# A change to a kernel

A Trainium2 kernel in raw Bass. Each change is traced through the code before it is run; then its result is given, and at the end why.

## The inputs

From the reference program:

~~~python
kernel_name = 'mk_gnn_preln_d1_gnn_r8_f48694'
_drawn_inputs = setup_inputs
def setup_inputs(seed: int=0):
    np.random.seed(seed)
    _w = jnp.asarray
    def _rec_inputs():
        import jax
        import jax.numpy as jnp
        _gk = jax.random.key(seed)
        x = -0.0003713 + 1 * jax.random.normal(jax.random.fold_in(_gk, 1), (12500, 128), jnp.float32)
        src = jax.random.randint(jax.random.fold_in(_gk, 2), (200000,), 0, 12500, jnp.int32)
        dst = jax.random.randint(jax.random.fold_in(_gk, 3), (200000,), 0, 12500, jnp.int32)
        _o = jnp.argsort(dst, stable=True)
        src = src[_o]
        dst = dst[_o]
        edge_attr_48 = -4.21973e-05 + 0.999841 * jax.random.normal(jax.random.fold_in(_gk, 11), (200000, 48), jnp.float32)
        return (x, src, dst, edge_attr_48)
    x, src, dst, edge_attr_48 = _rec_inputs()
    def _L0_gnn_setup():
        import jax, jax.numpy as jnp
        import numpy as np
        N_NODES = 12500
        N_EDGES = 200000
        NODE_DIM = 128
        EDGE_DIM = 48
        HID = 256
        OUT_DIM = 128
        IN_DIM = NODE_DIM + EDGE_DIM
        key = jax.random.key(seed)
        ks = jax.random.split(key, 10)
        def glorot(k, fan_in, fan_out):
            s = (6.0 / (fan_in + fan_out)) ** 0.5
            return jax.random.uniform(k, (fan_in, fan_out), jnp.float32, -s, s)
        return {'x': jax.random.normal(ks[0], (N_NODES, NODE_DIM), jnp.float32), 'edge_attr': jax.random.normal(ks[1], (N_EDGES, EDGE_DIM), jnp.float32), 'edge_index': jax.random.randint(ks[2], (2, N_EDGES), 0, N_NODES, jnp.int64), 'W1': glorot(ks[3], IN_DIM, HID), 'b1': jnp.zeros((HID,), jnp.float32), 'W2': glorot(ks[4], HID, HID), 'b2': jnp.zeros((HID,), jnp.float32), 'W3': glorot(ks[5], HID, OUT_DIM), 'b3': jnp.zeros((OUT_DIM,), jnp.float32)}
    _L0_gnn_all = _L0_gnn_setup()
    _L0_gnn_in = {k: v for k, v in _L0_gnn_all.items() if k in ('W1', 'b1', 'W2', 'b2', 'W3', 'b3')}
    del _L0_gnn_all
    return {'x': x, 'src': src, 'dst': dst, 'edge_attr_48': edge_attr_48, 'L0_gnn_W1': _L0_gnn_in['W1'], 'L0_gnn_b1': _L0_gnn_in['b1'], 'L0_gnn_W2': _L0_gnn_in['W2'], 'L0_gnn_b2': _L0_gnn_in['b2'], 'L0_gnn_W3': _L0_gnn_in['W3'], 'L0_gnn_b3': _L0_gnn_in['b3']}
def setup_inputs(seed=0):
    import zlib
    import numpy as np
    out = dict(_drawn_inputs(seed))
    spreads = {'L0_gnn_b1': (0.0, 0.273), 'L0_gnn_b2': (0.0, 0.1), 'L0_gnn_b3': (0.0, 0.1)}
    factors = {}
    for name, (base, spread) in spreads.items():
        noise = np.random.default_rng([zlib.crc32(name.encode()), seed]).standard_normal(out[name].shape)
        drawn = base * np.exp(spread * noise) if base else spread * noise
        out[name] = jnp.asarray(drawn.astype(out[name].dtype))
    for name, factor in factors.items():
        out[name] = (out[name] * factor).astype(out[name].dtype)
    return out
~~~

## The kernel

This version passes the check below. Parts that the changes do not touch are left out, as marked.

~~~python
from contextlib import ExitStack
import concourse.bass as bass
from concourse import mybir
ALU = mybir.AluOpType
ACT = mybir.ActivationFunctionType
AX = mybir.AxisListType
F32 = mybir.dt.float32
F32R = mybir.dt.float32r
I32 = mybir.dt.int32
def gnn_kernel(nc, x, dst, edge_attr, W1, b1, W2, b2, W3, b3, out):
    N, D = x.shape
    E, ED = edge_attr.shape
    HID = W1.shape[1]
    P = 128
    M = HID // P
    EPS = 1e-5
    PER = 4
    GROUP = P * PER
    NG = -(-E // GROUP)
    TAIL_P = (E - (NG - 1) * GROUP) // PER
    NPG = GROUP * N // E
    GPT = 14
    HALF = GPT // 2
    TILE = NPG * GPT
    TP = TILE // PER
    NT = -(-N // TILE)
    LAST_P = (N - (NT - 1) * TILE) // PER
    BANK = 512
    OVER = BANK - TILE
    WINDOW = 42
    REACH = (WINDOW - 1) / 2
    EARLY = 3
    SLACK = EARLY * NPG
    ROWS = 4
    FULL_ROWS = NG // P
    LAST_G = NG - FULL_ROWS * P
    FAR = float(1 << 20)
# ... lines 38 to 47 stand in the diff
        n = min(HALF, NG - g0)
        return n, min(n, NG - 1 - g0)
    def nodes_p(t):
        return LAST_P if isinstance(t, int) and t == NT - 1 else TP
    with ExitStack() as ctx:
        def sb(name, shape, dt=F32):
            return ctx.enter_context(nc.sbuf_tensor(name, shape, dt))
        def ps(name, shape, dt=F32):
            return ctx.enter_context(nc.psum_tensor(name, shape, dt))
        def sem(name):
            return ctx.enter_context(nc.semaphore(name))
        w1x_hi = sb("w1x_hi", [D, HID], F32R)
        w1x_lo = sb("w1x_lo", [D, HID], F32R)
        w1e_hi = sb("w1e_hi", [ROW2 + ED, HID], F32R)
        w1e_lo = sb("w1e_lo", [ROW2 + ED, HID], F32R)
        w2_hi = sb("w2_hi", [P, M, HID], F32R)
        w2_lo = sb("w2_lo", [P, M, HID], F32R)
# ... lines 65 to 68 left out
        zeros = sb("zeros", [P, 1])
        silu_try = sb("silu_try", [P, 1])
        ident = sb("ident", [P, P])
# ... lines 72 to 79 left out
        first_i = sb("first_i", [P, ROWS], I32)
        g = {n: sb("g_" + n, [P, ROWS]) for n in (
            "base", "middle", "minus_middle", "centre", "tilet", "tile", "tile_half", "pair", "parity",
# ... lines 83 to 85 left out
        rel = sb("rel", [P, NG, PER])
        offset_row = sb("offset_row", [1, ROWS * P], I32)
# ... lines 88 to 96 stand in the diff
        stats = sb("stats", [P, PER, 6])
        meanvar = sb("meanvar", [P, 2, PER, 2])
# ... lines 99 to 103 left out
        hT_hi = sb("hT_hi", [D, TILE], F32R)
        hT_lo = sb("hT_lo", [D, TILE], F32R)
        agg = sb("agg", [ED, TILE])
        agg_hilo = sb("agg_hilo", [ROW2 + ED, TILE], F32R)
        h = sb("h", [P, 2 * M, TILE])
        h1, h2 = h[:, 0:M], h[:, M:2 * M]
        h1_hi = sb("h1_hi", [P, M, TILE], F32R)
        h1_lo = sb("h1_lo", [P, M, TILE], F32R)
# ... lines 112 to 114 left out
        w2_in = load_w[:, 0:M * HID].rearrange("p (m n) -> p m n", m=M)
        w1x_in = load_w[:, M * HID:(M + 1) * HID]
        w1e_in = load_w[0:ROW2 + ED, (M + 1) * HID:(M + 2) * HID]
        gen_rel = h[:, :, :].rearrange("p m n -> p (m n)")[:, 0:NG * PER].rearrange(
            "p (g j) -> p g j", j=PER)
        tile_cols = xn[:, 1].rearrange("p q d -> p (q d)")[:, 0:TILE]
        tile_i = resid[:, 1].rearrange("p q d -> p (q d)")[:, 0:TILE].bitcast(I32)
        gen_raw = resid[:, 0].rearrange("p q d -> p (q d)")[:, 0:PER * ED].rearrange("p (j d) -> p j d", j=PER)
# ... lines 123 to 133 stand in the diff
        s_dst0 = sem("first_dst_rows_loaded")
        s_dst = sem("dst_loaded")
        s_pool_const = sem("pool_const")
        s_pool_zero = sem("pool_zero")
        s_idx = sem("index_step")
        s_small0 = sem("first_offsets_placed")
# ... lines 140 to 142 left out
        s_smallT = sem("small_transposed")
        s_off = sem("offsets_ready")
        s_relrow = sem("rel_rows_ready")
        s_relT = sem("rel_transposed")
        s_rel = sem("rel_ready")
# ... lines 148 to 153 left out
        s_carry0 = sem("carry_zeroed")
        s_carry0_act = sem("carry_zeroed_by_act")
# ... lines 156 to 162 stand in the diff
        s_agg_hi = sem("agg_hi_ready")
        s_agg_lo = sem("agg_lo_ready")
# ... lines 165 to 168 left out
        s_stats = sem("stats_ready")
# ... lines 170 to 180 left out
        s_h1 = sem("h1_ready")
        s_h1_hi = sem("h1_hi_ready")
        s_h1_lo = sem("h1_lo_ready")
        s_z2 = sem("z2_ready")
        s_h2 = sem("h2_ready")
# ... lines 186 to 189 left out
        def wait(eng, s, count):
            if isinstance(count, int) and count <= 0:
                return
            eng.wait_ge(s, count)
# ... lines 194 to 208 left out
        def has(i, lag, count):
            return not isinstance(i, int) or 0 <= i - lag < count
        def slot_turn(i, parity):
            return (i - parity) // 2 + 1
        @block.sync
        def _(sp):
            rows = dst[0:FULL_ROWS * P * GROUP].rearrange("(c r e) -> r c e", r=P, e=GROUP)
# ... lines 216 to 218 left out
            def load_edges(i, parity, half):
                n, full = groups_of(i, half)
                slot = 2 * parity + half
                wait(sp, s_summed, 2 * (i - 2) + half + 1)
                e0 = (i * GPT + half * HALF) * GROUP
                sp.dma_start(raw[:, slot, 0:full].rearrange("p g j d -> p g (j d)"),
                             edge_attr[bass.ds(e0, full * GROUP), :].rearrange(
                                 "(g p j) d -> p g (j d)", p=P, j=PER)).then_inc(s_edges[slot], 16)
                if full < n:
                    sp.dma_start(raw[0:TAIL_P, slot, full].rearrange("p j d -> p (j d)"),
                                 edge_attr[E - TAIL_P * PER:E, :].rearrange(
                                     "(p j) d -> p (j d)", j=PER)).then_inc(s_edges[slot], 16)
            def load_x(t, parity):
                wait(sp, s_plain, t - 1)
# ... lines 233 to 242 left out
            sp.dma_start(first_i[:, 0:FULL_ROWS], rows[:, :, 0], allow_slow_non_contiguous=True).then_inc(s_first, 16)
            sp.dma_start(dst_rows[:, 0, :], rows[:, 0, :]).then_inc(s_dst0, 16)
# ... lines 245 to 249 left out
            sp.dma_start(dst_rows[:, 1:FULL_ROWS, :], rows[:, 1:FULL_ROWS, :]).then_inc(s_dst, 16)
            sp.dma_start(dst_rows[0:LAST_G - 1, FULL_ROWS, :], last_rows).then_inc(s_dst, 16)
# ... lines 252 to 257 left out
            load_edges(1, 1, 0)
            sp.dma_start(w2_in, W2.rearrange("(m p) n -> p m n", p=P)).then_inc(s_weights, 16)
            sp.dma_start(w1x_in, W1[0:D, :]).then_inc(s_weights, 16)
            for a in (0, ROW2):
                sp.dma_start(w1e_in[a:a + ED, :], W1[D:D + ED, :]).then_inc(s_weights, 16)
            load_edges(1, 1, 1)
            sp.dma_start(b1c[:, :], b1.rearrange("(m p) -> p m", p=P), allow_slow_non_contiguous=True).then_inc(s_const, 16)
            sp.dma_start(b2c[:, :], b2.rearrange("(m p) -> p m", p=P), allow_slow_non_contiguous=True).then_inc(s_const, 16)
# ... lines 266 to 273 stand in the diff
                                 edge_attr[bass.ds(gr * GROUP, rows * PER), :].rearrange(
                                     "(p j) d -> p (j d)", j=PER)).then_inc(s_gen_raw, 16)
# ... lines 276 to 278 left out
                    load(gr, P)
                sp.wait_ge(s_gen_sum, (NG - 1) * NT)
# ... lines 281 to 292 stand in the diff
            sp.wait_ge(s_stored[0], 16 * (NT // 2))
            sp.wait_ge(s_stored[1], 16 * (NT // 2 + 1))
        WEIGHTS, CONSTS = 16 * 4, 16 * 4
        @block.gpsimd
        def _(pool):
            pool.iota(window_i[:, :], pattern=[[1, WINDOW]], base=0, channel_multiplier=0).then_inc(s_pool_const, 1)
            pool.iota(centre_i[:, :], pattern=[[NPG * P, ROWS]], base=0,
                      channel_multiplier=NPG).then_inc(s_pool_const, 1)
            pool.memset(zeros[:, :], 0.0).then_inc(s_pool_const, 1)
            pool.memset(ones, 1.0).then_inc(s_pool_const, 1)
            pool.wait_ge(s_pool_const, 4)
            pool.affine_select(out=ident[:, :], in_=ones, compare_op=ALU.is_equal, fill=0.0, base=0,
# ... lines 305 to 316 stand in the diff
                pool.wait_ge(s_eps, i + 1)
                wait(pool, s_xn, i - 1)
                wait(pool, s_nmr, i - 1)
                pool.tensor_tensor(rstd[0:np_, parity], vareps[0:np_, :], minus_half[0:np_, :],
                                   ALU.pow).then_inc(s_rstd, 1)
            def step(i, parity):
                if has(i, 0, NT):
# ... lines 324 to 329 stand in the diff
            def clear_bank(k):
                act.activation(agg_ps[0:ED, k, :], zeros[0:ED, :].broadcast_to([ED, BANK]),
                               ACT.Copy).then_inc(s_clear, 1)
            act.wait_ge(s_pool_const, 3)
            act.activation(silu_try[:, :], zeros[:, :], ACT.Silu)
            def clear_carry(k):
                a, b = ACT_ZEROS[k:k + 2]
                act.activation(agg_carry[:, a:b], zeros[0:ED, :].broadcast_to([ED, b - a]),
                               ACT.Copy).then_inc(s_carry0_act, 1)
# ... lines 339 to 353 stand in the diff
            act.activation(w2_hi[:, :, :].rearrange("p m n -> p (m n)"), w2_in.rearrange("p m n -> p (m n)"),
                           ACT.Copy).then_inc(s_w_hi, 1)
            act.activation(w1x_hi[:, :], w1x_in, ACT.Copy).then_inc(s_w_hi, 1)
            act.wait_ge(s_pool_zero, 3)
            for a in (0, ROW2):
                act.activation(w1e_hi[a:a + ED, :], w1e_in[a:a + ED, :], ACT.Copy).then_inc(s_w_hi, 1)
            def normalize(i, parity):
                np_ = nodes_p(i)
                act.wait_ge(s_x[parity], 16 * slot_turn(i, parity) + (16 if np_ != TP else 0))
                act.wait_ge(s_nmr, i + 1)
                wait(act, s_tp, i - 1)
                wait(act, s_plain, i - 1)
                for q in range(PER):
                    ln = act.activation(xn[0:np_, parity, q, :], x_t[0:np_, parity, q, :], ACT.Identity,
                                        bias=nmr[0:np_, parity, q:q + 1], scale=rstd[0:np_, parity, q:q + 1])
                ln.then_inc(s_xn, 1)
            def relu(t):
                n = PER * nodes_p(t)
                act.wait_ge(s_tp, t + 1)
                wait(act, s_z1, M * t)
                act.activation(hT_hi[:, 0:n], tp[:, 0:n], ACT.Relu).then_inc(s_hT, 1)
            def split_agg(t):
                n = PER * nodes_p(t)
                act.wait_ge(s_agg, t + 1)
                wait(act, s_z1, M * t)
                act.activation(agg_hilo[0:ED, 0:n], agg[:, 0:n], ACT.Copy).then_inc(s_agg_hi, 1)
            def activate2(t):
                n = PER * nodes_p(t)
# ... lines 382 to 395 stand in the diff
                    act.activation(h1_hi[:, m, 0:n], h1[:, m, 0:n], ACT.Copy).then_inc(s_h1_hi, 1)
            def step(i, parity):
# ... lines 398 to 415 stand in the diff
        def _(dve):
            links = [0]
# ... lines 418 to 422 left out
            link(*[dve.memset(tile[:, :], 0) for tile in (g["base"], farthest)])
            dve.wait_ge(s_pool_const, 2)
# ... lines 425 to 431 left out
            link(dve.tensor_scalar(g["pair"][:, :], g["tile_half"][:, :], MAGIC, -MAGIC, ALU.add, ALU.add),
                 dve.tensor_tensor(g["in_tile"][:, :], g["centre"][:, :], g["begin"][:, :], ALU.subtract))
            link(dve.scalar_tensor_tensor(g["parity"][:, :], g["pair"][:, :], -2.0, g["tile"][:, :],
                                          ALU.mult, ALU.add))
# ... lines 436 to 443 left out
            link(*[dve.tensor_copy(g["base"][0:r, c], first_i[0:r, c]) for r, c in row_sets])
# ... lines 445 to 456 left out
                 dve.scalar_tensor_tensor(g["before"][:, :], g["place"][:, :], 0.0, g["if_before"][:, :],
                                          ALU.is_lt, ALU.mult),
# ... lines 459 to 470 left out
            dve.scalar_tensor_tensor(g["placed"][:, 0:1], g["moved3"][:, 0:1], g["valid"][:, 0:1],
                                     g["at_centre"][:, 0:1], ALU.mult, ALU.add).then_inc(s_small0, 1)
# ... lines 473 to 475 left out
            def load_stats(i, parity):
                np_ = nodes_p(i)
                dve.wait_ge(s_x[parity], 16 * slot_turn(i, parity) + (16 if np_ != TP else 0))
                wait(dve, s_eps, i)
                wait(dve, s_nmr, i - 1)
                for q in range(PER):
                    st = dve.bn_stats(stats[0:np_, q, :], x_t[0:np_, parity, q, :])
                st.then_inc(s_stats, 1)
            def aggregate_stats(i, parity):
                np_ = nodes_p(i)
                for q in range(PER):
                    mv = dve.bn_aggr(meanvar[0:np_, parity, q, :], stats[0:np_, q, :])
                mv.then_inc(s_mv, 1)
                dve.wait_ge(s_mv, i + 1)
                wait(dve, s_rstd, i)
                dve.tensor_scalar(vareps[0:np_, :], meanvar[0:np_, parity, :, 1], EPS, None,
                                  ALU.add).then_inc(s_eps, 1)
            def shift_of_norm(i, parity):
                np_ = nodes_p(i)
                dve.wait_ge(s_rstd, i + 1)
                wait(dve, s_xn, i - 1)
                dve.scalar_tensor_tensor(nmr[0:np_, parity], meanvar[0:np_, parity, :, 0], -1.0,
                                         rstd[0:np_, parity], ALU.mult, ALU.mult).then_inc(s_nmr, 1)
            def onehot_of(i, parity, half):
                n, _ = groups_of(i, half)
                slot = 2 * parity + half
                cols = rel[:, :, :].rearrange("p g j -> p (g j)")[
# ... lines 503 to 506 left out
            def make_onehot(i, parity, half):
                wait(dve, s_summed, 2 * (i - 2) + half + 1)
                onehot_of(i, parity, half).then_inc(s_onehot, 1)
            def weights_lo():
                dve.wait_ge(s_w_hi, 4)
                dve.wait_ge(s_pool_zero, 4)
                for lo, whole, hi in (
                        (w2_lo[:, :, :].rearrange("p m n -> p (m n)"), w2_in.rearrange("p m n -> p (m n)"),
                         w2_hi[:, :, :].rearrange("p m n -> p (m n)")),
                        (w1x_lo[:, :], w1x_in, w1x_hi[:, :]),
                        (w1e_lo[0:ED, :], w1e_in[0:ED, :], w1e_hi[0:ED, :])):
                    dve.tensor_tensor(lo, whole, hi.bitcast(F32), ALU.subtract).then_inc(s_w_lo, 1)
            dve.wait_ge(s_small0T, 1)
            dve.tensor_copy(offset_row[:, 0:P], z3[0:1, 0, :]).then_inc(s_off0, 1)
            dve.wait_ge(s_rel, 1)
            make_onehot(0, 0, 0)
            make_onehot(0, 0, 1)
# ... lines 524 to 548 stand in the diff
                    chain[0] += 1
                    ins.then_inc(s_gen_chain, 1)
                    dve.wait_ge(s_gen_chain, chain[0])
                def turn(rounds, into, shift, sign):
                    for c in range(ROWS):
                        r = P if c < FULL_ROWS else LAST_G
                        dve.tensor_scalar(rel_rows[0:r, c, :], dst_rows[0:r, c, :], shift[0:r, c:c + 1], None,
                                          sign).then_inc(s_gen_rows, 1)
                    dve.wait_ge(s_gen_relT, ROWS * (rounds + 1))
# ... lines 558 to 564 stand in the diff
                step_of(dve.scalar_tensor_tensor(g["shift"][:, :], g["invalid"][:, :], FAR, g["middle"][:, :],
                                                 ALU.mult, ALU.add))
                dve.wait_ge(s_pool_zero, 4)
                step_of(dve.tensor_copy(tile_cols, tile_i))
# ... lines 569 to 577 stand in the diff
                        "p g j -> p (g j)")).then_inc(s_gen_chain, 1)
                    with dve.Fori(0, NT) as n:
# ... lines 580 to 589 left out
                        dve.tensor_scalar(gen_cols[:, :], gen_cols[:, :], -float(TILE), None,
                                          ALU.add).then_inc(s_gen_chain, 1)
                    dve.wait_ge(s_gen_chain, gr * (2 * NT + 1) + 2 * NT + 1 + before)
                with dve.Fori(0, NG) as gr:
                    group(gr)
            where_invalid(dve, mybir.EngineType.DVE, general_path)
# ... lines 596 to 602 stand in the diff
                dve.wait_ge(s_carry0_act, len(ACT_ZEROS) - 1)
                wait(dve, s_carried, t)
                wait(dve, s_agg_lo, t)
                dve.tensor_tensor(agg[:, 0:n], agg_ps[0:ED, parity, 0:n],
                                  agg_carry[:, bass.ds(t * TILE, n)], ALU.add).then_inc(s_agg, 1)
                if has(t, 0, NT - 1):
                    over = agg_carry[:, bass.ds((t + 1) * TILE, OVER)]
                    dve.tensor_tensor(over, agg_ps[0:ED, parity, TILE:BANK], over,
                                      ALU.add).then_inc(s_carried, 1)
            def agg_lo(t):
                n = PER * nodes_p(t)
                dve.wait_ge(s_agg_hi, t + 1)
                dve.tensor_tensor(agg_hilo[ROW2:ROW2 + ED, 0:n], agg[:, 0:n], agg_hilo[0:ED, 0:n].bitcast(F32),
                                  ALU.subtract).then_inc(s_agg_lo, 1)
            def relu_lo(t):
                n = PER * nodes_p(t)
                dve.wait_ge(s_hT, t + 1)
                wait(dve, s_z1, M * t)
                dve.scalar_tensor_tensor(hT_lo[:, 0:n], tp[:, 0:n], 0.0, hT_hi[:, 0:n].bitcast(F32),
                                         ALU.max, ALU.subtract).then_inc(s_hT_lo, 1)
            def h1_lo_part(t, m):
                n = PER * nodes_p(t)
                dve.wait_ge(s_h1_hi, M * t + m + 1)
                wait(dve, s_z2, M * t)
                dve.tensor_tensor(h1_lo[:, m, 0:n], h1[:, m, 0:n], h1_hi[:, m, 0:n].bitcast(F32),
                                  ALU.subtract).then_inc(s_h1_lo, 1)
            def add_x(t, parity):
                np_ = nodes_p(t)
                dve.wait_ge(s_xn, t + 1)
                wait(dve, s_out, t - 1)
# ... lines 633 to 636 left out
            def add_b3(t, parity):
# ... lines 638 to 641 left out
                dve.tensor_tensor(resid[0:np_, parity], resid[0:np_, parity],
                                  b3r[0:np_, :].unsqueeze(1).broadcast_to([np_, PER, D]),
                                  ALU.add).then_inc(s_resid, 1)
            def finish(t, parity):
# ... lines 646 to 648 left out
                wait(dve, s_stored[parity], 16 * (slot_turn(t, parity) - 1))
# ... lines 650 to 679 stand in the diff
        @block.tensor
        def _(pe):
            pe.wait_ge(s_pool_const, 6)
            n_groups = [P] * FULL_ROWS + [LAST_G]
            def turn_rows(c):
# ... lines 685 to 691 stand in the diff
            for _ in range(WARM0):
                pe.matmul(tp[:, 0:P], ident[:, :], ident[:, :], start=True, stop=True)
            pe.wait_ge(s_small0, 1)
# ... lines 695 to 711 stand in the diff
                def group(gr, rows):
                    with pe.Fori(0, NT) as n:
                        pe.wait_ge(s_gen_raw, (gr + 1) * 16)
                        pe.wait_ge(s_gen_onehot, gr * NT + n + 1)
                        for j in range(PER):
                            mm = pe.matmul(z3[0:ED, :, :].rearrange("p q d -> p (q d)")[:, 0:TILE],
                                           gen_raw[0:rows, j, :], gen_onehot[0:rows, j, :],
                                           start=(j == 0), stop=(j == PER - 1))
                        mm.then_inc(s_gen_sum, 1)
# ... lines 721 to 759 stand in the diff
                wait(pe, s_hT_lo, t)
                for q in range(PER):
                    tr = pe.transpose(tp[:, q * np_:(q + 1) * np_], xn[0:np_, parity, q, :],
                                      ident[0:np_, 0:np_])
                tr.then_inc(s_tp, 1)
# ... lines 765 to 771 stand in the diff
                    pe.wait_ge(s_weights, WEIGHTS)
# ... lines 773 to 801 stand in the diff
                np_ = nodes_p(t)
                wait(pe, s_out, t)
                pe.wait_ge(s_h2, M * t + M)
                for q in range(PER):
                    for k in range(M):
                        mm = pe.matmul(z3[0:np_, q, :], h2[:, k, q * np_:(q + 1) * np_],
                                       w3[:, k, :], start=(k == 0), stop=(k == M - 1))
                mm.then_inc(s_z3, 1)
            def step(i, parity):
                if has(i, 1, NT):
# ... lines 812 to 845 stand in the diff
    import numpy as _np
# ... lines 847 to 859 left out
~~~

## The check

Each version is built for the chip and then run in the instruction-level simulator with its race detector on. The run must end, and the outputs must be finite and agree with the reference within bounds. A version can fail by a data race, a semaphore race, a deadlock, NaN or inf, wrong values, a read of memory that it has not written, or a refusal by the build. The simulator fills memory that was never written with NaN and refuses most reads of bytes that still belong to an earlier tile.

## Change 1, to the kernel above

~~~diff
--- before.py
+++ after.py
@@ -38,10 +38,11 @@
     ROW2 = 64
     MAGIC = 1.5 * 2.0 ** 23
     assert N * GROUP == NPG * E and E % PER == 0 and N % PER == 0
-    assert (2 * HALF - EARLY) * PER * WINDOW >= PER * TILE
+    PAIRS = GPT // 2
+    STAGED = PAIRS * WINDOW
     assert WINDOW <= OVER and FULL_ROWS == ROWS - 1
-    LOOP_FIRST, LOOP_END = 4, 24
-    WARM0, WARM1, WARM2 = 10, 6, 4
+    LOOP_FIRST, LOOP_END = 4, 22
+    WARM0, WARM1 = 10, 6
     STEPS = NT + 2
     def groups_of(i, half):
         g0 = i * GPT + half * HALF if isinstance(i, int) else 0
@@ -88,9 +89,10 @@
         any_invalid = sb("any_invalid", [1, 1], I32)
         raw = sb("raw", [P, 4, HALF, PER, ED])
         onehot = sb("onehot", [P, 4, HALF * PER, WINDOW])
+        staged = sb("staged", [ROW2 + ED, 2, PAIRS, WINDOW])
         agg_carry = sb("agg_carry", [ED, NT * TILE + OVER])
-        POOL_ZEROS = 5 * TILE
-        ACT_ZEROS = (POOL_ZEROS, 10 * TILE, 15 * TILE, 21 * TILE, NT * TILE + OVER)
+        POOL_ZEROS = 2 * TILE
+        ACT_ZEROS = (POOL_ZEROS, 14 * TILE, 25 * TILE, NT * TILE + OVER)
         gen_onehot = onehot[:, 2:4].rearrange("p s e w -> p (s e w)")[:, 0:PER * TILE].rearrange(
             "p (j n) -> p j n", j=PER)
         x_t = sb("x_t", [P, 2, PER, D])
@@ -123,11 +125,14 @@
         gen_cols = sb("gen_cols", [P, PER])
         agg_ps = ps("agg_ps", [P, 2, BANK])
         tp = ps("tp", [P, BANK])
-        z1 = ps("z1", [P, M, BANK])
-        z2 = ps("z2", [P, M, BANK])
+        stage = ps("stage", [P, BANK])
+        z = ps("z", [P, M, BANK])
         z3 = ps("z3", [P, PER, D])
-        row_banks = (z1[:, 0, :], z1[:, 1, :], z2[:, 0, :], z2[:, 1, :])
-        invalid_sum = z2[0:1, 1, 500:502]
+        row_banks = (z[:, 0, :], z[:, 1, :], z3[:, :, :].rearrange("p q d -> p (q d)"), tp)
+        gen_row_banks = row_banks[0:FULL_ROWS] + (stage,)
+        invalid_sum = z[0:1, 1, 500:502]
+        def rows_turned(c, banks=row_banks):
+            return banks[c][:, 0:PER * (P if c < FULL_ROWS else LAST_G)].rearrange("p (j r) -> p j r", j=PER)
         s_weights = sem("weights_loaded")
         s_const = sem("const_loaded")
         s_first = sem("first_dst_loaded")
@@ -156,7 +161,9 @@
         s_edges = [sem(f"edges_loaded{k}") for k in range(4)]
         s_onehot = sem("onehot_ready")
         s_summed = sem("half_summed")
-        s_summed_part = sem("part_of_half_summed")
+        s_stage_clear = sem("stage_clear")
+        s_staged = sem("sums_staged")
+        s_placed = sem("batch_placed")
         s_closed = sem("bank_closed")
         s_clear = sem("bank_clear")
         s_agg = sem("agg_ready")
@@ -266,8 +273,9 @@
             sp.dma_start(b3r[:, :], b3.rearrange("(r n) -> r n", r=1).broadcast_to([P, D])).then_inc(s_const, 16)
             sp.dma_start(w3[:, :, :], W3.rearrange("(m p) n -> p m n", p=P)).then_inc(s_const, 16)
             load_x(1, 1)
-            for half in range(2):
-                load_edges(2, 0, half)
+            for t in (2, 3):
+                for half in range(2):
+                    load_edges(t, t % 2, half)
             def general_loads():
                 def load(gr, rows):
                     sp.dma_start(gen_raw[0:rows].rearrange("p j d -> p (j d)"),
@@ -281,12 +289,12 @@
                 load(NG - 1, TAIL_P)
             where_invalid(sp, mybir.EngineType.SP, general_loads)
             def step(i, parity):
-                if has(i, -2, NT):
-                    load_edges(i + 2, parity, 0)
+                if has(i, -3, NT):
+                    load_edges(i + 3, 1 - parity, 0)
                 if has(i, -1, NT):
                     load_x(i + 1, 1 - parity)
-                if has(i, -2, NT):
-                    load_edges(i + 2, parity, 1)
+                if has(i, -3, NT):
+                    load_edges(i + 3, 1 - parity, 1)
                 if has(i, 2, NT):
                     store(i - 2, parity)
             pipeline(sp, step)
@@ -305,12 +313,9 @@
                                pattern=[[-1, P]], channel_multiplier=1).then_inc(s_pool_const, 1)
             pool.memset(one[:, :], 1.0).then_inc(s_pool_const, 1)
             pool.memset(minus_half[:, :], -0.5).then_inc(s_pool_const, 1)
-            pool.wait_ge(s_pool_const, 5)
-            pool.wait_ge(s_small0, 1)
             pool.memset(agg_hilo[:, :].bitcast(F32), 0.0).then_inc(s_pool_zero, 1)
             pool.memset(w1e_hi[:, :].bitcast(F32), 0.0).then_inc(s_pool_zero, 1)
             pool.memset(w1e_lo[:, :].bitcast(F32), 0.0).then_inc(s_pool_zero, 1)
-            pool.iota(tile_i[:, :], pattern=[[1, TILE]], base=0, channel_multiplier=0).then_inc(s_pool_zero, 1)
             pool.memset(agg_carry[:, 0:POOL_ZEROS], 0.0).then_inc(s_carry0, 1)
             def rstd_of(i, parity):
                 np_ = nodes_p(i)
@@ -324,6 +329,7 @@
                     rstd_of(i, parity)
             pool.wait_ge(s_pool_const, 7)
             rstd_of(0, 0)
+            pool.iota(tile_i[:, :], pattern=[[1, TILE]], base=0, channel_multiplier=0).then_inc(s_pool_zero, 1)
             pipeline(pool, step)
         @block.scalar
         def _(act):
@@ -339,15 +345,21 @@
             def rel_of(c):
                 n = P if c < FULL_ROWS else LAST_G
                 act.wait_ge(s_relT, c + 1)
-                act.activation(rel[:, c * P:c * P + n, :],
-                               row_banks[c].rearrange("p (j r) -> p r j", j=PER)[:, 0:n, :],
+                act.activation(rel[:, c * P:c * P + n, :], rows_turned(c).rearrange("p j r -> p r j"),
                                ACT.Copy).then_inc(s_rel, 1)
+            def stage_sums(t, parity):
+                act.wait_ge(s_summed, 2 * t + 2)
+                if not isinstance(t, int) or t > 1:
+                    act.wait_ge(s_placed, t)
+                act.activation(staged[:, parity].rearrange("d k w -> d (k w)"), stage[0:ROW2 + ED, 0:STAGED],
+                               ACT.Copy).then_inc(s_staged, 1)
+            act.activation(stage[:, :], zeros[:, :].broadcast_to([P, BANK]), ACT.Copy).then_inc(s_stage_clear, 1)
             for k in range(2):
                 clear_bank(k)
             clear_carry(0)
             rel_of(0)
+            stage_sums(0, 0)
             clear_carry(1)
-            clear_carry(2)
             for c in range(1, ROWS):
                 rel_of(c)
             act.wait_ge(s_weights, WEIGHTS)
@@ -382,14 +394,14 @@
                 for m in range(M):
                     act.wait_ge(s_z2, M * t + m + 1)
                     wait(act, s_z3, t)
-                    act.activation(h2[:, m, 0:n], z2[:, m, 0:n], ACT.Silu,
+                    act.activation(h2[:, m, 0:n], z[:, m, 0:n], ACT.Silu,
                                    bias=b2c[:, m:m + 1]).then_inc(s_h2, 1)
             def activate1(t):
                 n = PER * nodes_p(t)
                 for m in range(M):
                     act.wait_ge(s_z1, M * t + m + 1)
                     wait(act, s_h1_lo, M * (t - 1) + m + 1)
-                    act.activation(h1[:, m, 0:n], z1[:, m, 0:n], ACT.Silu,
+                    act.activation(h1[:, m, 0:n], z[:, m, 0:n], ACT.Silu,
                                    bias=b1c[:, m:m + 1]).then_inc(s_h1, 1)
                     act.wait_ge(s_h1, M * t + m + 1)
                     wait(act, s_z2, M * t)
@@ -398,18 +410,21 @@
                 if has(i, 1, NT):
                     relu(i - 1)
                 if isinstance(i, int) and i == 1:
-                    clear_carry(3)
+                    clear_carry(2)
+                if has(i, 1, NT):
+                    split_agg(i - 1)
                 if has(i, 1, NT - 2):
                     act.wait_ge(s_carried, i)
                     clear_bank(1 - parity)
-                if has(i, 1, NT):
-                    split_agg(i - 1)
-                if has(i, 0, NT):
-                    normalize(i, parity)
                 if has(i, 2, NT):
                     activate2(i - 2)
                 if has(i, 1, NT):
                     activate1(i - 1)
+                if has(i, 0, NT):
+                    normalize(i, parity)
+                if has(i, -1, NT):
+                    stage_sums(i + 1, 1 - parity)
+            stage_sums(1, 1)
             normalize(0, 0)
             pipeline(act, step)
         @block.vector
@@ -524,25 +539,27 @@
             dve.wait_ge(s_dst, 64)
             for c in range(1, ROWS):
                 rows_of(c)
-            make_onehot(1, 1, 0)
-            load_stats(0, 0)
-            dve.wait_ge(s_stats, 1)
-            aggregate_stats(0, 0)
-            make_onehot(1, 1, 1)
             dve.wait_ge(s_relrow, ROWS)
             link(reduce_of(P, slice(1, FULL_ROWS)), reduce_of(LAST_G, slice(FULL_ROWS, ROWS)))
-            shift_of_norm(0, 0)
             link(dve.scalar_tensor_tensor(g["valid"][:, 1:ROWS], farthest[:, 1:ROWS], REACH, g["ok3"][:, 1:ROWS],
                                           ALU.is_le, ALU.mult))
             link(dve.tensor_tensor(g["chosen"][:, 1:ROWS], g["moved3"][:, 1:ROWS], g["valid"][:, 1:ROWS], ALU.mult),
                  dve.tensor_scalar(g["invalid"][:, :], g["valid"][:, :], -1.0, 1.0, ALU.mult, ALU.add))
             dve.tensor_tensor(g["placed"][:, 1:ROWS], g["chosen"][:, 1:ROWS], g["at_centre"][:, 1:ROWS],
                               ALU.add).then_inc(s_small, 1)
-            weights_lo()
+            make_onehot(1, 1, 0)
+            load_stats(0, 0)
+            dve.wait_ge(s_stats, 1)
+            aggregate_stats(0, 0)
+            make_onehot(1, 1, 1)
+            shift_of_norm(0, 0)
             dve.wait_ge(s_smallT, 1)
             dve.tensor_copy(offset_row[:, P:], z3[0:1, 1:ROWS, :].rearrange("p q d -> p (q d)"))
             dve.tensor_reduce(any_invalid[:, :], invalid_sum, AX.X, ALU.max).then_inc(s_off, 1)
+            weights_lo()
             dve.wait_ge(s_rel, ROWS)
+            for half in range(2):
+                make_onehot(2, 0, half)
             def general_path():
                 chain = [0]
                 def step_of(ins):
@@ -558,7 +575,7 @@
                     for c in range(ROWS):
                         r = P if c < FULL_ROWS else LAST_G
                         ins = dve.tensor_copy(into[:, c * P:c * P + r, :],
-                                              row_banks[c].rearrange("p (j r) -> p r j", j=PER)[:, 0:r, :])
+                                              rows_turned(c, gen_row_banks).rearrange("p j r -> p r j"))
                     step_of(ins)
                 dve.wait_ge(s_relT, ROWS)
                 step_of(dve.tensor_scalar(g["ok1"][:, :], g["valid"][:, :], FAR, None, ALU.mult))
@@ -569,9 +586,9 @@
                 dve.wait_ge(s_carry0, 1)
                 dve.wait_ge(s_carry0_act, len(ACT_ZEROS) - 1)
                 turn(0, gen_rel, g["ok1"], ALU.add)
-                dve.wait_ge(s_onehot, 4)
+                dve.wait_ge(s_onehot, 6)
                 turn(1, rel, g["shift"], ALU.subtract)
-                dve.wait_ge(s_summed_part, 1)
+                dve.wait_ge(s_summed, 4)
                 before = chain[0]
                 def group(gr):
                     dve.tensor_copy(gen_cols[:, :], gen_rel[:, bass.ds(gr, 1), :].rearrange(
@@ -596,7 +613,7 @@
             def carry_over(t, parity):
                 n = PER * nodes_p(t)
                 if isinstance(t, int) and t == NT - 1:
-                    dve.wait_ge(s_summed, 2 * NT)
+                    dve.wait_ge(s_placed, NT)
                 else:
                     dve.wait_ge(s_closed, t + 1)
                 dve.wait_ge(s_carry0, 1)
@@ -650,30 +667,28 @@
                 dve.tensor_tensor(out_t[0:np_, parity], z3[0:np_, :, :], resid[0:np_, parity],
                                   ALU.add).then_inc(s_out, 1)
             def step(i, parity):
-                if has(i, 2, NT):
-                    h1_lo_part(i - 2, 0)
+                if has(i, 1, NT):
+                    relu_lo(i - 1)
+                    carry_over(i - 1, 1 - parity)
                 if has(i, 0, NT):
                     load_stats(i, parity)
+                    dve.wait_ge(s_stats, i + 1)
                 if has(i, 1, NT):
-                    carry_over(i - 1, 1 - parity)
-                if has(i, 0, NT):
-                    dve.wait_ge(s_stats, i + 1)
-                if has(i, 2, NT):
-                    h1_lo_part(i - 2, 1)
+                    agg_lo(i - 1)
                 if has(i, 0, NT):
                     aggregate_stats(i, parity)
-                if has(i, 1, NT):
-                    relu_lo(i - 1)
-                    agg_lo(i - 1)
+                if has(i, -2, NT):
+                    make_onehot(i + 2, parity, 0)
                 if has(i, 0, NT):
                     shift_of_norm(i, parity)
-                if has(i, -1, NT):
-                    make_onehot(i + 1, 1 - parity, 0)
                 if has(i, 1, NT):
+                    h1_lo_part(i - 1, 0)
                     add_x(i - 1, 1 - parity)
+                    h1_lo_part(i - 1, 1)
+                if has(i, -2, NT):
+                    make_onehot(i + 2, parity, 1)
+                if has(i, 1, NT):
                     add_b3(i - 1, 1 - parity)
-                if has(i, -1, NT):
-                    make_onehot(i + 1, 1 - parity, 1)
                 if has(i, 2, NT):
                     finish(i - 2, parity)
             pipeline(dve, step)
@@ -685,7 +700,7 @@
                 r = n_groups[c]
                 pe.wait_ge(s_relrow, c + 1)
                 for j in range(PER):
-                    tr = pe.transpose(row_banks[c][:, j * P:j * P + r],
+                    tr = pe.transpose(rows_turned(c)[:, j, :],
                                       rel_rows[0:r, c, :].rearrange("r (p j) -> r j p", j=PER)[:, j, :],
                                       ident[0:r, 0:r])
                 tr.then_inc(s_relT, 1)
@@ -695,17 +710,14 @@
             pe.matmul(z3[0:1, 0, :], g["placed"][:, 0:1], ident[:, :], start=True, stop=True).then_inc(s_small0T, 1)
             turn_rows(0)
             for k in range(WARM1):
-                pe.matmul(tp[0:ED, 0:WINDOW], ident[:, 0:ED], ident[:, 0:WINDOW], start=True, stop=True)
-                pe.matmul(tp[ROW2:ROW2 + ED, 0:WINDOW], ident[:, 0:ED], ident[:, 0:WINDOW], start=True, stop=True,
-                          tile_position=(0, ROW2))
-            for k in range(WARM2):
                 pe.matmul(tp[:, 0:P], ident[:, :], ident[:, :], start=True, stop=True)
             def general_path():
+                pe.wait_ge(s_staged, 2)
                 for rounds in range(2):
                     for c, r in enumerate(n_groups):
                         pe.wait_ge(s_gen_rows, ROWS * rounds + c + 1)
                         for j in range(PER):
-                            tr = pe.transpose(row_banks[c][:, j * P:j * P + r],
+                            tr = pe.transpose(rows_turned(c, gen_row_banks)[:, j, :],
                                               rel_rows[0:r, c, :].rearrange("r (p j) -> r j p", j=PER)[:, j, :],
                                               ident[0:r, 0:r])
                         tr.then_inc(s_gen_relT, 1)
@@ -721,39 +733,58 @@
                 with pe.Fori(0, NG - 1) as gr:
                     group(gr, P)
                 group(NG - 1, TAIL_P)
-            def offsets_of(i):
-                count = sum(groups_of(i, half)[0] for half in range(2))
+            def batch_of(b):
+                t = isinstance(b, int)
+                first = 0 if t and b == 0 else -EARLY
+                last = sum(groups_of(b, half)[0] for half in range(2)) if t and b == NT - 1 else GPT - EARLY
+                return first, last
+            def offsets_of(b):
+                first, last = batch_of(b)
                 _, offsets = nc.values_load_multi_w_load_instructions(
-                    offset_row[0:1, bass.ds(i * GPT, count)], engines=[mybir.EngineType.PE],
+                    offset_row[0:1, bass.ds(b * GPT + first, last - first)], engines=[mybir.EngineType.PE],
                     min_val=0, max_val=2 * BANK - WINDOW,
                     skip_runtime_bounds_check_because="valid groups lie within SLACK of their tile")
                 return offsets
             banks = agg_ps[:, :, :].rearrange("p k n -> p (k n)")
             pe.wait_ge(s_clear, 2)
-            def sum_tile(i, parity, offsets):
-                sum_groups(i, parity, 0, offsets[0:HALF])
-                sum_groups(i, parity, 1, offsets[HALF:])
-            def sum_groups(i, parity, half, offsets, a=0, b=HALF):
-                n, full = groups_of(i, half)
-                slot = 2 * parity + half
-                if a == 0:
-                    pe.wait_ge(s_edges[slot], 16 * slot_turn(i, parity) + (16 if full < n else 0))
-                    pe.wait_ge(s_onehot, 2 * i + half + 1)
-                for k in range(a, min(b, n)):
-                    group = half * HALF + k
-                    rows = P if k < full else TAIL_P
-                    if group == GPT - EARLY and has(i, -1, NT):
-                        pe.wait_ge(s_clear, i + 2)
+            def sum_tile(i, parity):
+                counts = [groups_of(i, half) for half in range(2)]
+                total = sum(n for n, _ in counts)
+                wait(pe, s_staged, i)
+                for pair in range(PAIRS):
+                    for k in (2 * pair, 2 * pair + 1):
+                        n, full = counts[k // HALF]
+                        slot = 2 * parity + k // HALF
+                        if k % HALF == 0:
+                            pe.wait_ge(s_edges[slot], 16 * slot_turn(i, parity) + (16 if full < n else 0))
+                            pe.wait_ge(s_onehot, 2 * i + k // HALF + 1)
                     for j in range(PER):
-                        mm = pe.matmul(banks[0:ED, bass.ds(offsets[k], WINDOW)],
-                                       raw[0:rows, slot, k, j, :], onehot[0:rows, slot, k * PER + j, :],
-                                       start=False, stop=True, skip_group_check=True)
-                    if group == EARLY - 1 and has(i, 1, NT):
+                        for side in range(2):
+                            half, k = divmod(2 * pair + side, HALF)
+                            if 2 * pair + side < total:
+                                rows = P if k < counts[half][1] else TAIL_P
+                                at = ROW2 * side
+                                mm = pe.matmul(stage[at:at + ED, pair * WINDOW:(pair + 1) * WINDOW],
+                                               raw[0:rows, 2 * parity + half, k, j, :],
+                                               onehot[0:rows, 2 * parity + half, k * PER + j, :],
+                                               start=(pair == 0 and j == 0), stop=True, skip_group_check=True,
+                                               tile_position=(0, at))
+                                if 2 * pair + side == HALF - 1 and j == PER - 1:
+                                    mm.then_inc(s_summed, 1)
+                mm.then_inc(s_summed, 1)
+            def place_batch(b, parity, offsets):
+                first, last = batch_of(b)
+                pe.wait_ge(s_staged, b + 1)
+                wait(pe, s_clear, b + 1)
+                for offset, k in zip(offsets, range(first, last)):
+                    group = k % GPT
+                    at = ROW2 * (group % 2)
+                    mm = pe.matmul(banks[0:ED, bass.ds(offset, WINDOW)], ident[0:ROW2 + ED, at:at + ED],
+                                   staged[:, parity if k >= 0 else 1 - parity, group // 2, :],
+                                   start=False, stop=True, skip_group_check=True)
+                    if k == EARLY - 1 and has(b, 1, NT):
                         mm.then_inc(s_closed, 1)
-                if b < HALF:
-                    mm.then_inc(s_summed_part, 1)
-                else:
-                    mm.then_inc(s_summed, 1)
+                mm.then_inc(s_placed, 1)
             def transposes(t, parity):
                 np_ = nodes_p(t)
                 pe.wait_ge(s_xn, t + 1)
@@ -765,7 +796,6 @@
             def layer1(t):
                 n = PER * nodes_p(t)
                 pe.wait_ge(s_hT_lo, t + 1)
-                wait(pe, s_h1, M * t)
                 if isinstance(t, int) and t == 0:
                     pe.wait_ge(s_w_lo, 3)
                     pe.wait_ge(s_w_hi, 4)
@@ -773,29 +803,27 @@
                     pe.wait_ge(s_const, CONSTS)
                 for m in range(M):
                     cols = slice(m * P, (m + 1) * P)
-                    pe.matmul(z1[:, m, 0:n], w1x_hi[:, cols], hT_hi[:, 0:n], start=True, stop=False)
-                    pe.matmul(z1[:, m, 0:n], w1x_lo[:, cols], hT_hi[:, 0:n], start=False, stop=False)
-                    pe.matmul(z1[:, m, 0:n], w1x_hi[:, cols], hT_lo[:, 0:n], start=False, stop=False)
+                    wait(pe, s_h2, M * (t - 1) + m + 1)
+                    pe.matmul(z[:, m, 0:n], w1x_hi[:, cols], hT_hi[:, 0:n], start=True, stop=False)
+                    pe.matmul(z[:, m, 0:n], w1x_lo[:, cols], hT_hi[:, 0:n], start=False, stop=False)
+                    pe.matmul(z[:, m, 0:n], w1x_hi[:, cols], hT_lo[:, 0:n], start=False, stop=False)
                     if m == 0:
                         pe.wait_ge(s_agg_lo, t + 1)
-                    pe.matmul(z1[:, m, 0:n], w1e_hi[:, cols], agg_hilo[:, 0:n], start=False, stop=False)
-                    pe.matmul(z1[:, m, 0:n], w1e_lo[:, cols], agg_hilo[:, 0:n],
+                    pe.matmul(z[:, m, 0:n], w1e_hi[:, cols], agg_hilo[:, 0:n], start=False, stop=False)
+                    pe.matmul(z[:, m, 0:n], w1e_lo[:, cols], agg_hilo[:, 0:n],
                               start=False, stop=True).then_inc(s_z1, 1)
             def layer2(t):
                 n = PER * nodes_p(t)
-                wait(pe, s_h2, M * t)
-                for k in range(M):
-                    pe.wait_ge(s_h1_hi, M * t + k + 1)
-                    for m in range(M):
-                        pe.matmul(z2[:, m, 0:n], w2_hi[:, k, m * P:(m + 1) * P], h1_hi[:, k, 0:n],
-                                  start=(k == 0), stop=False)
-                        pe.matmul(z2[:, m, 0:n], w2_lo[:, k, m * P:(m + 1) * P], h1_hi[:, k, 0:n],
-                                  start=False, stop=False)
+                pe.wait_ge(s_h1, M * t + M)
                 for m in range(M):
+                    cols = slice(m * P, (m + 1) * P)
                     for k in range(M):
-                        if m == 0:
-                            pe.wait_ge(s_h1_lo, M * t + k + 1)
-                        mm = pe.matmul(z2[:, m, 0:n], w2_hi[:, k, m * P:(m + 1) * P], h1_lo[:, k, 0:n],
+                        pe.wait_ge(s_h1_hi, M * t + k + 1)
+                        pe.matmul(z[:, m, 0:n], w2_hi[:, k, cols], h1_hi[:, k, 0:n], start=(k == 0), stop=False)
+                        pe.matmul(z[:, m, 0:n], w2_lo[:, k, cols], h1_hi[:, k, 0:n], start=False, stop=False)
+                    for k in range(M):
+                        pe.wait_ge(s_h1_lo, M * t + k + 1)
+                        mm = pe.matmul(z[:, m, 0:n], w2_hi[:, k, cols], h1_lo[:, k, 0:n],
                                        start=False, stop=(k == M - 1))
                     mm.then_inc(s_z2, 1)
             def layer3(t):
@@ -812,34 +840,36 @@
                     layer1(i - 1)
                 if has(i, -1, NT):
                     offsets = offsets_of(i + 1)
+                    sum_tile(i + 1, 1 - parity)
                 if has(i, 2, NT):
                     layer3(i - 2)
                 if has(i, 0, NT):
                     transposes(i, parity)
                 if has(i, -1, NT):
-                    sum_tile(i + 1, 1 - parity, offsets)
+                    place_batch(i + 1, 1 - parity, offsets)
                 if has(i, 1, NT):
                     layer2(i - 1)
+            pe.wait_ge(s_stage_clear, 1)
+            sum_tile(0, 0)
             pe.wait_ge(s_off0, 1)
-            offsets = offsets_of(0)
-            sum_tile(0, 0, offsets)
-            offsets = offsets_of(1)
             for c in range(1, ROWS):
                 turn_rows(c)
-            sum_groups(1, 1, 0, offsets[0:HALF])
-            sum_groups(1, 1, 1, offsets[HALF:], 0, HALF - EARLY)
-            transposes(0, 0)
             pe.wait_ge(s_small, 1)
+            pe.wait_ge(s_rel, ROWS)
             for c in range(1, ROWS):
                 pe.matmul(z3[0:1, c, :], g["placed"][:, c:c + 1], ident[:, :], start=True, stop=True)
-            pe.wait_ge(s_rel, ROWS)
             for c in range(FULL_ROWS):
                 pe.matmul(invalid_sum[:, 0:1], g["invalid"][:, c:c + 1], one[:, :],
                           start=(c == 0), stop=(c == FULL_ROWS - 1))
             pe.matmul(invalid_sum[:, 1:2], g["invalid"][0:LAST_G, FULL_ROWS:ROWS], one[0:LAST_G, :],
                       start=True, stop=True, skip_group_check=True).then_inc(s_smallT, 1)
+            sum_tile(1, 1)
+            transposes(0, 0)
+            first_offsets = offsets_of(0)
+            offsets = offsets_of(1)
             where_invalid(pe, mybir.EngineType.PE, general_path)
-            sum_groups(1, 1, 1, offsets[HALF:], HALF - EARLY, HALF)
+            place_batch(0, 0, first_offsets)
+            place_batch(1, 1, offsets)
             pipeline(pe, step)
 _INS = ["x", "dst", "edge_attr_48", "L0_gnn_W1", "L0_gnn_b1", "L0_gnn_W2", "L0_gnn_b2", "L0_gnn_W3", "L0_gnn_b3"]
 def kernel(**inputs):
~~~

### Trace

1. The hunks in order.
- Constants: PAIRS=7, STAGED=294; LOOP_END 24→22; an assertion and WARM2 go.
- SBUF: new `staged` [112,2,7,42]; carry zeroing is split into a pool part and three ACT parts.
- PSUM: `z1`/`z2` merge into `z`, `stage` and `rows_turned` are new; row banks change.
- Semaphores: `s_summed_part` goes; `s_stage_clear`, `s_staged` and `s_placed` come.
- SP: edges load three tiles ahead.
- Pool: two waits go; the `tile_i` iota moves after `rstd_of(0, 0)`.
- ACT: `stage_sums`, `z` reads, step order.
- DVE: prologue order, onehots two tiles ahead, general-path waits, last `carry_over` wait, step order.
- PE: row turning, `sum_tile`, `place_batch`, layers 1 and 2, prologue.

2. Numbers: NG=391, NPG=32, TILE=448, NT=28, FULL_ROWS=3, LAST_G=7, TAIL_P=80. Tile 27 has 13 groups (7+6, with `full`=5 in half 1). The old assertion guarded `gen_onehot`: 2·28·42=2352 ≥ 4·448=1792. PSUM: agg_ps 2, tp 1, stage 1, z 2, z3 1, so 7 banks of 8. `staged` costs 2352 bytes; the large buffers total roughly 170 KiB, well under the limit.

3. Do the `stage` sums accumulate properly? Side 0 writes partitions 0–47, side 1 partitions 64–111. `start=(pair == 0 and j == 0)` runs once per side. The Trainium skill's PSUM page says a first matmul clears bits over the bank times the quadrants it writes: 0–1 for side 0, 2–3 for side 1. So neither clears the other. Pairs 1–6 find clear bits at j=0, overwrite, then add. Columns end at 294, inside the bank.

4. Placement contracts over 112 partitions, including 48–63. Who writes those? `act.activation(stage[:, :], zeros...)` zeroes all 128 partitions and 512 columns, and PE waits on `s_stage_clear`. Matmuls leave those rows' data alone, so `staged` gets zeros there. Tile 27 omits group 13; its columns keep tile 26's finite sums, and batch 27 stops at k=12. Identity columns `at:at+ED` select the right half. No NaN enters through 0·NaN.

5. Batches: b=0 covers 0..10 (11 groups), b=1..26 cover −3..10 (14), b=27 covers −3..12 (16): 11+364+16=391. `offset_row[b*14+first]` starts at 0, 11, 25, ..., 375. k=−3 gives group 11, `11//2`=5, side 1, slot `1 - parity`: the previous tile. `sum_tile` put group 11 at pair 5 side 1. The indices agree.

6. Can a `staged` slot be overwritten early? `stage_sums(t)` waits `s_placed` ≥ t, meaning batches 0..t−1; batch t−1 is the last reader of tile t−2. For t=0,1 there is no earlier tile. PE's `wait(pe, s_staged, i)` holds tile i until tile i−1 has left `stage`. Both directions are ordered.

7. Does the first `s_summed` increment cover half 0? It is on group 6, pair 3, side 0, j=3, its last reader. The TensorE page says matmuls complete in program order. The half-1 waits stand before pair 3, since k=7 shares it. The last increment sits on pair 6, side 1, or side 0 for tile 27. DVE's `2*(i-2)+half+1` and SP's equal wait therefore protect onehot and raw. At step i SP loads tile i+3 into tile i+1's slot after that sum.

8. Bank clearing. Batch b waits `s_clear` ≥ b+1: two initial clears serve 0 and 1; ACT step 1 makes the third after `s_carried` 1; step 26 makes the 28th. Groups 11–13, which can reach the next bank, are now in the batch that waits for it. `s_closed` follows k=2 in b=1..27, reaching 27, what `carry_over(26)` needs; tile 27 waits `s_placed` 28. Remaining groups 3..10 work in the other bank, under the same EARLY bound. `split_agg` now precedes the clear and the clear still waits `s_carried`.

9. Shared `z`. `layer2(t)` waits `s_h1` ≥ 2t+2, both layer-1 reads done. `layer1(t)` waits `s_h2` ≥ 2(t−1)+m+1 per half, so layer 2's values are read first. At t=0, outside the general path, the earlier readers are `rel_of` (PE waits `s_rel` 4) and the `invalid_sum` reduce, which precedes `relu_lo(0)` on DVE, whose `s_hT_lo` layer 1 awaits. Halves are separate banks, so ACT on m=0 does not meet PE on m=1.

10. Row banks in the prologue. Row 2 uses `z3`, written after `s_off0` says DVE read the first offsets. Row 3 uses `tp`, 28 packed columns; PE waits `s_rel` ≥ 4 before `transposes(0)`. `z3[0:1, c]` and `invalid_sum` also follow that wait. Packed reads use the same `rows_turned`, so rel's order is kept.

11. Is there a prologue cycle? ACT's `stage_sums(0)` needs sum 0, which needs onehot 0, which needs `rel_of(0)`: all earlier. PE turns rows 1–3, ACT reads them, DVE raises `s_small`; DVE then makes onehot 1 before waiting `s_smallT`. PE sums tile 1, ACT stages it before `normalize(0)`, and PE's transpose follows. Pool's iota needs `s_eps` 1, raised before `weights_lo` waits `s_pool_zero` 4. That wait also orders `tile_i` before `resid[:, 1]` is reused. ACT's 3 is reached earlier.

12. Middle step i=10. PE layer1(9) needs `relu_lo(9)` and `agg_lo(9)`, early in DVE's step, with batch 10 already placed, and `activate2(8)`, before `activate1(9)` on ACT. Sum 11 needs onehot 11 (step 9) and edges 11 (step 8). Transposes 10 need `normalize(10)`, which needs `shift_of_norm(10)`, before DVE's `h1_lo_part(9)`. ACT then stages 11, needing placed 11 (batch 10, done). PE places 11 and runs layer 2. Every arrow points to earlier work.

13. The removed pool waits guarded no address these memsets touch in the printed lines. ACT_ZEROS has four bounds, giving three clears: two in the prologue, the third in step 1; `carry_over(0)` waits 3, and step 1's `relu(0)` before it needs only `s_tp` 1.

14. General path: it waits `s_onehot` 6, `s_summed` 4, and PE waits `s_staged` 2 before reusing `stage`; slots 2–3 are free by then. Values left there are finite.

15. PE holds `first_offsets` and `offsets` (25 values) in the prologue, and steps load 14 or 16; the old prologue kept 14. The register allocation is not printed, and neither is `pipeline`, whose pair stepping suits 4..22 (18 trips).

16. Weighing: no ordering or indexing fault emerged. The riskiest new access is the 112-row read of `stage`, closed by the full-bank zeroing and `s_stage_clear`; the residual doubt is register pressure at build. The forecast is a pass.

Verdict before the run: it passes the check (chance of passing: 77 in 100).

### Result

The version passed the check. It also gave the right result on a Trainium2 chip.

## Why change 1 passed

A near version failed with a data race:

~~~text
PsumBankConflict: PSUM bank conflict (core 0): Activation READ(stage) and the earlier PE WRITE(stage) both use PSUM bank 3, partitions 0-31, and nothing orders them: the earlier instruction is PE instruction #89 and engine Activation is only synchronized with PE instructions through #77.
Prior Instruction I-1789 :  PE Matmult out=[dt.float32@stage_set+325:[[512, 128], [1, 7]]] in=[dt.float32@ident_set:[[128, 7], [1, 7]], dt.float32@rel_rows_set+1539:[[2048, 7], [4, 128]]] start_tensor_calc=True stop_tensor_calc=True is_transpose=True tile_size=(32, 128) tile_position=(0, 0)  update:S[rel_transposed]++1
[cut]
~~~

From that version to this one (the hunks that bear on the fault; 3 others are left out):

~~~diff
--- before.py
+++ after.py
@@ -129,10 +129,9 @@
         z = ps("z", [P, M, BANK])
         z3 = ps("z3", [P, PER, D])
-        SPARE = 304
-        row_banks = (z[:, 0, :], z[:, 1, :], z3[:, :, :].rearrange("p q d -> p (q d)"),
-                     stage[:, SPARE:SPARE + PER * LAST_G])
-        invalid_sum = stage[0:1, 500:502]
-        def rows_turned(c):
-            return row_banks[c].rearrange("p (j r) -> p j r", j=PER)[:, :, 0:P if c < FULL_ROWS else LAST_G]
+        row_banks = (z[:, 0, :], z[:, 1, :], z3[:, :, :].rearrange("p q d -> p (q d)"), tp)
+        gen_row_banks = row_banks[0:FULL_ROWS] + (stage,)
+        invalid_sum = z[0:1, 1, 500:502]
+        def rows_turned(c, banks=row_banks):
+            return banks[c][:, 0:PER * (P if c < FULL_ROWS else LAST_G)].rearrange("p (j r) -> p j r", j=PER)
         s_weights = sem("weights_loaded")
         s_const = sem("const_loaded")
@@ -713,9 +713,10 @@
                 pe.matmul(tp[:, 0:P], ident[:, :], ident[:, :], start=True, stop=True)
             def general_path():
+                pe.wait_ge(s_staged, 2)
                 for rounds in range(2):
                     for c, r in enumerate(n_groups):
                         pe.wait_ge(s_gen_rows, ROWS * rounds + c + 1)
                         for j in range(PER):
-                            tr = pe.transpose(rows_turned(c)[:, j, :],
+                            tr = pe.transpose(rows_turned(c, gen_row_banks)[:, j, :],
                                               rel_rows[0:r, c, :].rearrange("r (p j) -> r j p", j=PER)[:, j, :],
                                               ident[0:r, 0:r])
~~~

The easiest place to break is the `stage` bank. `stage_sums(0, 0)` lets ACT read it after `act.wait_ge(s_summed, 2 * t + 2)`, while PE goes on to `turn_rows(1)` to `turn_rows(3)`.

In the near version row 3 was turned into `stage[:, SPARE:SPARE + PER * LAST_G]`. The message's PE write fits its last transpose: 304 + 3·7 = 325, `rel_rows` at 3·512 + 3 = 1539, update `rel_transposed`. ACT was synchronized through #77, and three rows of four transposes end at #89. The reader is therefore likely `stage_sums(0, 0)`; `rel_of(3)` waits `s_relT` for 4.

The message states the rule: same bank, partitions 0-31, nothing ordering the pair. The PSUM page agrees that disjoint columns of one bank and quadrant still collide.

Here `row_banks` ends in `tp`, so the prologue's row turning leaves `stage` alone. `tp` is handed on safely: PE waits `pe.wait_ge(s_rel, ROWS)` before `transposes(0, 0)`. `stage` itself is rewritten only after `wait(pe, s_staged, i)`, or in the general path after `pe.wait_ge(s_staged, 2)`.

The trace in hindsight. Steps 6 and 10 decided it: `s_staged` orders PE's sums against ACT's read, and row 3 in `tp` is read before `transposes(0, 0)`. Step 14 adds the general path's `s_staged` wait. No step asks whether row turning may meet `stage_sums(0, 0)` in one bank, the fault of the near version; step 16 ranks the 112-row read as riskiest instead.

Step 15's "18 trips" is a guess: 4..22 is 18 steps, and pair stepping would make 9 trips; `pipeline` is not printed. The register doubt there and step 2's "roughly 170 KiB" also rest on unprinted lines; the passing build shows that registers and SBUF suffice for this version, not that the figure is right. Step 2's 2352 is the size of `onehot` slots 2 and 3, not the old assertion's left side, which is (14 - 3)·4·42 = 1848. The recounted sums hold: 391 groups, 28 clears, `s_closed` 27.

To carry over. When a change places scratch columns in a PSUM bank that another engine evacuates, check order by bank and quadrant between every writer and that reader, disjoint columns included.
